# Cross-attention: softmax normalisation and PSUM evacuation redistributed among GpSimd, Vector and Scalar engines

A Trainium2 kernel in raw Bass, reviewed for correctness before it was run.

## The reference

~~~python
import numpy as np
import jax
import jax.numpy as jnp
def _softmax(x, axis=-1):
    return jax.nn.softmax(x, axis=axis)
def _gelu(x):
    return jax.nn.gelu(x, approximate=True)
def _silu(x):
    return jax.nn.silu(x)
def _sigmoid(x):
    return jax.nn.sigmoid(x)
def _layernorm(x, axis=-1, eps=1e-05):
    m = jnp.mean(x, axis=axis, keepdims=True)
    v = jnp.var(x, axis=axis, keepdims=True)
    return (x - m) / jnp.sqrt(v + eps)
def _scatter_add(tgt, idx, src, axis=0):
    return tgt.at[idx].add(src)
def _segment_sum(src, seg, n):
    return jax.ops.segment_sum(src, seg, n)
kernel_name = 'mk_decoder_postln_d1_seqx_r8_4095b5'
def setup_inputs(seed: int=0):
    np.random.seed(seed)
    _w = jnp.asarray
    def _rec_inputs():
        import jax
        import jax.numpy as jnp
        _rk = jax.random.key(seed)
        x = 0.002226 + 0.9996 * jax.random.normal(jax.random.fold_in(_rk, 1), (64, 128, 128), jnp.float32)
        _lenS = 128 - jax.random.randint(jax.random.fold_in(_rk, 7), (64,), 0, max(1, 128 // 4) + 1, jnp.int32)
        _lenS2 = 120 - jax.random.randint(jax.random.fold_in(_rk, 8), (64,), 0, max(1, 120 // 4) + 1, jnp.int32)
        _ctx_1024P = jax.random.normal(jax.random.fold_in(_rk, 11), (64, 16, 128), jnp.float32)
        _ctx_1024c = jax.random.dirichlet(jax.random.fold_in(_rk, 511), 0.3 * jnp.ones((16,), jnp.float32), (64, 120))
        _ctx_1024t = jnp.einsum('bsk,bkd->bsd', _ctx_1024c, _ctx_1024P)
        _ctx_1024t = _ctx_1024t * jax.lax.rsqrt(jnp.mean(jnp.square(_ctx_1024t)) + 1e-12) * 0.953939
        ctx_1024 = -0.000125008 + 0.999885 * (_ctx_1024t + 0.3 * jax.random.normal(jax.random.fold_in(_rk, 611), (64, 120, 128), jnp.float32))
        return (x, ctx_1024)
    x, ctx_1024 = _rec_inputs()
    def _L0_attn_setup():
        import jax, jax.numpy as jnp
        import numpy as np
        D_MODEL = 128
        N_HEADS = 16
        D_HEAD = D_MODEL // N_HEADS
        key = jax.random.key(seed)
        ks = jax.random.split(key, 5)
        B, S = (1, 256)
        x = jax.random.normal(ks[0], (B, S, D_MODEL), dtype=jnp.float32)
        lim = float(np.sqrt(6.0 / (2 * D_MODEL)))
        def w(k):
            return jax.random.uniform(k, (D_MODEL, D_MODEL), jnp.float32, -lim, lim)
        return {'x': x, 'Wq': w(ks[1]), 'bq': jnp.zeros((D_MODEL,), jnp.float32), 'Wk': w(ks[2]), 'bk': jnp.zeros((D_MODEL,), jnp.float32), 'Wv': w(ks[3]), 'bv': jnp.zeros((D_MODEL,), jnp.float32), 'Wo': w(ks[4]), 'bo': jnp.zeros((D_MODEL,), jnp.float32)}
    _L0_attn_all = _L0_attn_setup()
    _L0_attn_in = {k: v for k, v in _L0_attn_all.items() if k in ('Wq', 'bq', 'Wk', 'bk', 'Wv', 'bv', 'Wo', 'bo')}
    del _L0_attn_all
    def _L0_xattn_setup():
        import jax, jax.numpy as jnp
        import numpy as np
        EPS = 1e-05
        def layer_norm(x, g, b):
            mu = jnp.mean(x, axis=-1, keepdims=True)
            var = jnp.var(x, axis=-1, keepdims=True)
            return (x - mu) * jax.lax.rsqrt(var + EPS) * g + b
        key = jax.random.key(seed)
        ks = jax.random.split(key, 8)
        dim, heads, dim_head = (128, 16, 64)
        inner = heads * dim_head
        b, n, m = (8, 512, 64)
        s = dim ** (-0.5)
        return {'x': jax.random.normal(ks[0], (b, n, dim), jnp.float32), 'latents': jax.random.normal(ks[1], (b, m, dim), jnp.float32), 'ln_m_g': jnp.ones((dim,), jnp.float32), 'ln_m_b': jnp.zeros((dim,), jnp.float32), 'ln_l_g': jnp.ones((dim,), jnp.float32), 'ln_l_b': jnp.zeros((dim,), jnp.float32), 'Wq': jax.random.normal(ks[2], (dim, inner), jnp.float32) * s, 'Wkv': jax.random.normal(ks[3], (dim, 2 * inner), jnp.float32) * s, 'Wout': jax.random.normal(ks[4], (inner, dim), jnp.float32) * s}
    _L0_xattn_all = _L0_xattn_setup()
    _L0_xattn_in = {k: v for k, v in _L0_xattn_all.items() if k in ('ln_m_g', 'ln_m_b', 'ln_l_g', 'ln_l_b', 'Wq', 'Wkv', 'Wout')}
    del _L0_xattn_all
    def _L0_ffn_setup():
        import jax, jax.numpy as jnp
        import numpy as np
        B, S, D = (1, 256, 128)
        E, K, F = (8, 2, 176)
        NS = 2
        SCALE = 2.5
        def _swiglu_mlp(x, wg, wu, wd):
            return jax.nn.silu(x @ wg) * (x @ wu) @ wd
        key = jax.random.key(seed)
        ks = jax.random.split(key, 8)
        s = 0.02
        return {'hidden_states': jax.random.normal(ks[0], (B, S, D), jnp.float32), 'gate_w': jax.random.normal(ks[1], (E, D), jnp.float32) * s, 'w_gate': jax.random.normal(ks[2], (E, D, F), jnp.float32) * s, 'w_up': jax.random.normal(ks[3], (E, D, F), jnp.float32) * s, 'w_down': jax.random.normal(ks[4], (E, F, D), jnp.float32) * s, 'sw_gate': jax.random.normal(ks[5], (D, F * NS), jnp.float32) * s, 'sw_up': jax.random.normal(ks[6], (D, F * NS), jnp.float32) * s, 'sw_down': jax.random.normal(ks[7], (F * NS, D), jnp.float32) * s}
    _L0_ffn_all = _L0_ffn_setup()
    _L0_ffn_in = {k: v for k, v in _L0_ffn_all.items() if k in ('gate_w', 'w_gate', 'w_up', 'w_down', 'sw_gate', 'sw_up', 'sw_down')}
    del _L0_ffn_all
    return {'x': x, 'ctx_1024': ctx_1024, 'L0_attn_Wq': _L0_attn_in['Wq'], 'L0_attn_bq': _L0_attn_in['bq'], 'L0_attn_Wk': _L0_attn_in['Wk'], 'L0_attn_bk': _L0_attn_in['bk'], 'L0_attn_Wv': _L0_attn_in['Wv'], 'L0_attn_bv': _L0_attn_in['bv'], 'L0_attn_Wo': _L0_attn_in['Wo'], 'L0_attn_bo': _L0_attn_in['bo'], 'L0_xattn_ln_m_g': _L0_xattn_in['ln_m_g'], 'L0_xattn_ln_m_b': _L0_xattn_in['ln_m_b'], 'L0_xattn_ln_l_g': _L0_xattn_in['ln_l_g'], 'L0_xattn_ln_l_b': _L0_xattn_in['ln_l_b'], 'L0_xattn_Wq': _L0_xattn_in['Wq'], 'L0_xattn_Wkv': _L0_xattn_in['Wkv'], 'L0_xattn_Wout': _L0_xattn_in['Wout'], 'L0_ffn_gate_w': _L0_ffn_in['gate_w'], 'L0_ffn_w_gate': _L0_ffn_in['w_gate'], 'L0_ffn_w_up': _L0_ffn_in['w_up'], 'L0_ffn_w_down': _L0_ffn_in['w_down'], 'L0_ffn_sw_gate': _L0_ffn_in['sw_gate'], 'L0_ffn_sw_up': _L0_ffn_in['sw_up'], 'L0_ffn_sw_down': _L0_ffn_in['sw_down']}
def reference(x, ctx_1024, L0_attn_Wq, L0_attn_bq, L0_attn_Wk, L0_attn_bk, L0_attn_Wv, L0_attn_bv, L0_attn_Wo, L0_attn_bo, L0_xattn_ln_m_g, L0_xattn_ln_m_b, L0_xattn_ln_l_g, L0_xattn_ln_l_b, L0_xattn_Wq, L0_xattn_Wkv, L0_xattn_Wout, L0_ffn_gate_w, L0_ffn_w_gate, L0_ffn_w_up, L0_ffn_w_down, L0_ffn_sw_gate, L0_ffn_sw_up, L0_ffn_sw_down):
    import jax
    import jax.numpy as jnp
    def _L0_attn_ref(x, Wq, bq, Wk, bk, Wv, bv, Wo, bo):
        import jax, jax.numpy as jnp
        import numpy as np
        D_MODEL = 128
        N_HEADS = 16
        D_HEAD = D_MODEL // N_HEADS
        B, S, _ = x.shape
        H, d = (N_HEADS, D_HEAD)
        q = x @ Wq.T + bq
        k = x @ Wk.T + bk
        v = x @ Wv.T + bv
        def to_z(t):
            return t.reshape(B, S, H, d).transpose(0, 2, 1, 3).reshape(B * H, S, d)
        q = jax.nn.softplus(to_z(q))
        k = jax.nn.softplus(to_z(k))
        v = to_z(v)
        kv = jnp.cumsum(k[:, :, :, None] * v[:, :, None, :], axis=1)
        k1 = jnp.cumsum(k, axis=1)
        num = jnp.einsum('zsD,zsDe->zse', q, kv)
        den = jnp.sum(q * k1, axis=-1, keepdims=True)
        out = num / den
        out = out.reshape(B, H, S, d).transpose(0, 2, 1, 3).reshape(B, S, H * d)
        return out @ Wo.T + bo
    def _L0_xattn_ref(x, latents, ln_m_g, ln_m_b, ln_l_g, ln_l_b, Wq, Wkv, Wout):
        import jax, jax.numpy as jnp
        import numpy as np
        EPS = 1e-05
        def layer_norm(x, g, b):
            mu = jnp.mean(x, axis=-1, keepdims=True)
            var = jnp.var(x, axis=-1, keepdims=True)
            return (x - mu) * jax.lax.rsqrt(var + EPS) * g + b
        heads, dim_head = (16, 64)
        scale = dim_head ** (-0.5)
        x = layer_norm(x, ln_m_g, ln_m_b)
        lat = layer_norm(latents, ln_l_g, ln_l_b)
        b, m, _ = lat.shape
        q = lat @ Wq
        kv_input = jnp.concatenate([x, lat], axis=1)
        kv = kv_input @ Wkv
        k, v = jnp.split(kv, 2, axis=-1)
        def split_heads(t):
            return t.reshape(t.shape[0], t.shape[1], heads, dim_head).transpose(0, 2, 1, 3)
        q, k, v = (split_heads(q), split_heads(k), split_heads(v))
        dots = jnp.einsum('bhid,bhjd->bhij', q, k) * scale
        attn = jax.nn.softmax(dots, axis=-1)
        out = jnp.einsum('bhij,bhjd->bhid', attn, v)
        out = out.transpose(0, 2, 1, 3).reshape(b, m, heads * dim_head)
        return out @ Wout
    def _L0_ffn_ref(hidden_states, gate_w, w_gate, w_up, w_down, sw_gate, sw_up, sw_down):
        import jax, jax.numpy as jnp
        import numpy as np
        B, S, D = (1, 256, 128)
        E, K, F = (8, 2, 176)
        NS = 2
        SCALE = 2.5
        def _swiglu_mlp(x, wg, wu, wd):
            return jax.nn.silu(x @ wg) * (x @ wu) @ wd
        identity = hidden_states
        x = hidden_states.reshape(-1, hidden_states.shape[-1])
        T = x.shape[0]
        logits = x.astype(jnp.float32) @ gate_w.astype(jnp.float32).T
        scores = jax.nn.softmax(logits, axis=-1)
        topk_w, topk_i = jax.lax.top_k(scores, K)
        topk_w = topk_w / (topk_w.sum(-1, keepdims=True) + 1e-20) * SCALE
        combine = jnp.zeros((T, E), jnp.float32).at[jnp.arange(T)[:, None], topk_i].set(topk_w)
        g = jax.nn.silu(jnp.einsum('td,edf->etf', x, w_gate)) * jnp.einsum('td,edf->etf', x, w_up)
        expert_out = jnp.einsum('etf,efd->etd', g, w_down)
        y = jnp.einsum('te,etd->td', combine, expert_out).astype(x.dtype)
        y = y.reshape(identity.shape)
        return y + _swiglu_mlp(identity, sw_gate, sw_up, sw_down)
    x = _layernorm(x + _L0_attn_ref(x, L0_attn_Wq, L0_attn_bq, L0_attn_Wk, L0_attn_bk, L0_attn_Wv, L0_attn_bv, L0_attn_Wo, L0_attn_bo), axis=-1)
    x = _layernorm(x + _L0_xattn_ref(ctx_1024, x, L0_xattn_ln_m_g, L0_xattn_ln_m_b, L0_xattn_ln_l_g, L0_xattn_ln_l_b, L0_xattn_Wq, L0_xattn_Wkv, L0_xattn_Wout), axis=-1)
    x = _layernorm(x + _L0_ffn_ref(x, L0_ffn_gate_w, L0_ffn_w_gate, L0_ffn_w_up, L0_ffn_w_down, L0_ffn_sw_gate, L0_ffn_sw_up, L0_ffn_sw_down), axis=-1)
    return x
_drawn_inputs = setup_inputs
def setup_inputs(seed=0):
    import zlib
    import numpy as np
    out = dict(_drawn_inputs(seed))
    spreads = {'L0_attn_bq': (0.0, 0.8),
     'L0_attn_bk': (0.0, 0.8),
     'L0_attn_bv': (0.0, 0.1),
     'L0_attn_bo': (0.0, 0.1),
     'L0_xattn_ln_m_g': (1.0, 0.2),
     'L0_xattn_ln_m_b': (0.0, 0.1),
     'L0_xattn_ln_l_g': (1.0, 0.2),
     'L0_xattn_ln_l_b': (0.0, 0.1)}
    factors = {'L0_ffn_gate_w': 5.396,
     'L0_ffn_w_gate': 4.684,
     'L0_ffn_w_up': 4.676,
     'L0_ffn_w_down': 4.66,
     'L0_ffn_sw_gate': 5.935,
     'L0_ffn_sw_up': 5.901,
     'L0_ffn_sw_down': 5.943}
    for name, (base, spread) in spreads.items():
        noise = np.random.default_rng([zlib.crc32(name.encode()), seed]).standard_normal(out[name].shape)
        drawn = base * np.exp(spread * noise) if base else spread * noise
        out[name] = jnp.asarray(drawn.astype(out[name].dtype))
    for name, factor in factors.items():
        out[name] = (out[name] * factor).astype(out[name].dtype)
    return out
~~~

## The kernel before

This version passed the check below.

Parts that the change does not touch are left out, as marked.

~~~python
from contextlib import ExitStack
import concourse.bass as bass
from concourse import mybir
F32 = mybir.dt.float32
F32R = mybir.dt.float32r
ALU = mybir.AluOpType
ACT = mybir.ActivationFunctionType
AX = mybir.AxisListType.X
P = 128
EXPERTS = 8
B = 64
S = 128
D = 128
C = 120
H = 16
EPS = 1e-5
def wait(engine, semaphore, count):
    if not isinstance(count, int) or count > 0:
        engine.wait_ge(semaphore, count)
def wait_apart(engine, opened, *waits):
    waits = [(semaphore, count if isinstance(count, int) else engine.to_reg(count)) for semaphore, count in waits]
    engine.wait_ge(opened, 1)
# ... lines 23 to 36 left out
class Room:
    def __init__(self, nc, stack, tag):
        self.nc, self.stack, self.tag = nc, stack, tag
    def sbuf(self, name, shape, dtype=F32):
        return self.stack.enter_context(self.nc.sbuf_tensor(f"{self.tag}_{name}", shape, dtype))
    def psum(self, name, shape):
        return self.stack.enter_context(self.nc.psum_tensor(f"{self.tag}_{name}", shape, F32))
    def sem(self, name):
        return self.stack.enter_context(self.nc.semaphore(f"{self.tag}_{name}"))
# ... lines 46 to 61 left out
class LaterWeights:
    def __init__(self, nc, stack, gains, w_q, w_kv, w_out, gate_w, w_gate, w_up, w_down, sw_gate, sw_up, sw_down):
        room = Room(nc, stack, "w")
        I = w_q.shape[1]
        F, FS = w_gate.shape[2], sw_gate.shape[1]
        FE = EXPERTS * F
        FA = FE + FS
# ... lines 69 to 103 left out
def linear_attention(nc, X, lat, ident, tri, x, weights, biases, later):
    E = D // H
    NE = E + 1
    QK = 2 * D
    PAIRS = B // 2
    with ExitStack() as stack:
# ... lines 110 to 164 left out
        QUART = B // 4
# ... lines 166 to 187 left out
        def _(pool):
# ... lines 189 to 194 left out
            def step(t, par):
# ... lines 196 to 201 left out
                if here(s1):
                    pair = X[:, bass.ds(s1 * 2 * D, 2 * D)]
                    nc.gpsimd.tensor_tensor(pair.rearrange("p (b d) -> p b d", b=2), pair.rearrange("p (b d) -> p b d", b=2),
                                            b_o[:].unsqueeze(1).broadcast_to([P, 2, D]), ALU.add).then_inc(bias_added, 1)
                    pool.wait_ge(v_ready, s1 + 1)
                    nc.gpsimd.tensor_tensor(v[:, 1 - par], v[:, 1 - par], b_v[:].unsqueeze(1).broadcast_to([P, 2, D]),
# ... lines 208 to 219 left out
        def _(act):
# ... lines 221 to 229 left out
            act.wait_ge(wT_psum, 1)
            nc.scalar.copy(w[:], ps_t[:]).then_inc(wT_ready, 1)
            def step(t, par):
                s3, s4 = t - 3, t - 4
                if here(t):
                    act.wait_ge(xT_psum, t + 1)
                    nc.scalar.copy(turned[:, 0:2, :], ps_t[:, 0:2 * S]).then_inc(xT_ready, 1)
                def normalise(out, rows, column, ready):
                    nc.scalar.activation(out, rows, ACT.Identity, bias=shift[:, par, column:column + 1],
# ... lines 239 to 246 left out
                if here(s3):
                    act.wait_ge(aT_psum, s3 + 1)
                    nc.scalar.copy(turned[:, 2:4, :], ps_t[:, 2 * S:4 * S]).then_inc(aT_ready, 1)
                if here(t):
                    act.wait_ge(qk_psum, t + 1)
# ... lines 252 to 263 left out
                    wait(act, kv_ready, t * 2 - 2)
                    nc.scalar.copy(v[:, par].rearrange("p u d -> p (u d)"), ps_vy[:, 0:2 * D]).then_inc(v_ready, 1)
            pipelined(act, step, PAIRS, 4, 4)
        @block.vector
        def _(dve):
# ... lines 269 to 280 left out
            def step(t, par):
# ... lines 282 to 289 left out
                if here(s4):
                    dve.wait_ge(scale_ready, s4 + 1)
                    wait(dve, x1_ready, s4 * 2 - 2)
                    nc.vector.scalar_tensor_tensor(shift[:, par, :].rearrange("p (k u) -> p k u", k=2),
                                                   mom[:, par, :, 0].unsqueeze(1).broadcast_to([P, 2, 2]), -1.0,
                                                   scale[:, par, :].rearrange("p (k u) -> p k u", k=2), ALU.mult,
                                                   ALU.mult).then_inc(shift_ready, 1)
                if here(s2):
                    numerators(s2, par, 1)
                    nc.vector.tensor_tensor(prod[:, :, E].rearrange("p u h d -> p u (h d)"),
                                            ps_den[:, 0:2 * D].rearrange("p (u f) -> p u f", u=2), qk[:, par, :, 0:D],
                                            ALU.mult).then_inc(den_taken, 1)
                    dve.wait_ge(den_taken, s2 + 1)
                    wait(dve, att_ready, s2)
# ... lines 304 to 311 left out
                if here(s2):
                    dve.wait_ge(numden_ready, s2 + 1)
                    nc.vector.reciprocal(inv[:], numden[:, :, E, :]).then_inc(inv_ready, 1)
                if here(s3):
                    wait_apart(dve, b_lo_ready, (sum_ready, s3 + 1), (mom_ready, s3 * 2))
                    for u in range(2):
                        nc.vector.bn_stats(stat[:, u, :], res[:, 1 - par, u, :]).then_inc(stat_ready, 1)
                if here(s2):
                    dve.wait_ge(inv_ready, s2 + 1)
                    wait(dve, aT_psum, s2)
                    nc.vector.tensor_tensor(att[:].rearrange("p u h e -> p u e h"), numden[:, :, 0:E, :],
# ... lines 323 to 328 left out
                if here(s3):
# ... lines 330 to 332 left out
                    nc.vector.tensor_scalar(square[:, 1 - par, 2:4], mom[:, 1 - par, :, 1], 1.0 + EPS, EPS * EPS,
                                            ALU.mult, ALU.add).then_inc(square_ready, 1)
            pipelined(dve, step, PAIRS, 6, 4)
        @block.tensor
# ... lines 337 to 400 left out
def cross_attention(nc, X, lat, ctx, ident, later):
    DH = 64
    I = H * DH
    K = C + S
    KT = K // 2
    PAIRS = H // 2
    UNITS = 2 * PAIRS
    ROUNDS = B // 2
    RINGS = 4
    LEAD = 3
    GANG = 4
    GANGS = UNITS // GANG
    with ExitStack() as stack:
# ... lines 414 to 423 left out
        V = room.sbuf("V", [KT, 2, 2, 2, I // 2])
# ... lines 425 to 428 left out
        probT = room.sbuf("probT", [KT, GANG, 2, 2, S])
        outT = room.sbuf("outT", [P, GANGS, 2, 2, S])
        hsum = room.sbuf("hsum", [P, 2, D])
        stat = room.sbuf("stat", [P, 2, 6])
# ... lines 433 to 440 left out
        xnew = room.sbuf("xnew", [P, 2, D])
        ps_S = room.psum("ps_S", [P, RINGS, 512])
        ps_T = room.psum("ps_T", [P, 512])
        ps_O = room.psum("ps_O", [P, 512])
        ps_G = room.psum("ps_G", [P, 512])
        ps_V = room.psum("ps_V", [P, 512])
        ones_ready, spread_ready = room.sem("ones_ready"), room.sem("spread_ready")
        part_ready = room.sem("part_ready")
# ... lines 449 to 457 left out
        G_psum, G_hi_ready, G_lo_ready = room.sem("G_psum"), room.sem("G_hi_ready"), room.sem("G_lo_ready")
        V_psum, V_ready = room.sem("V_psum"), room.sem("V_ready")
        S_psum, max_ready, exp_ready = room.sem("S_psum"), room.sem("max_ready"), room.sem("exp_ready")
        inv_ready, prob_ready = room.sem("inv_ready"), room.sem("prob_ready")
        T_psum, probT_ready, O_psum = room.sem("T_psum"), room.sem("probT_ready"), room.sem("O_psum")
        outT_ready, y_psum = room.sem("outT_ready"), room.sem("y_psum")
        sum_ready, stat_ready, mom_ready = room.sem("sum_ready"), room.sem("stat_ready"), room.sem("mom_ready")
        half_ready, vare_ready, rstd_ready = room.sem("half_ready"), room.sem("vare_ready"), room.sem("rstd_ready")
        xnew_ready, x2_ready = room.sem("xnew_ready"), room.sem("x2_ready")
        block = stack.enter_context(nc.Block())
        def rounds(engine, body):
            body(0, 0)
            body(1, 1)
            with engine.Fori(1, ROUNDS // 2) as i:
                for parity in range(2):
                    body(i * 2 + parity, parity)
        def later_round(r):
            return not isinstance(r, int) or r > 0
        @block.sync
        def _(sp):
            def load(b, par):
                pair = bass.ds(b, 2)
                sp.dma_start(nk[0:C, par, :, 0, :], ctx[pair].rearrange("b s d -> s b d")).then_inc(ctx_loaded[par], 16)
                sp.dma_start(nk[C:KT, par, :, 0, :], lat[pair, 0:KT - C, :].rearrange("b s d -> s b d")
                             ).then_inc(lat_loaded[par], 16)
                sp.dma_start(nk[:, par, :, 1, :], lat[pair, KT - C:S, :].rearrange("b s d -> s b d")
                             ).then_inc(lat_loaded[par], 16)
            load(0, 0)
            load(2, 1)
            with sp.Fori(1, ROUNDS // 2) as i:
                for par in range(2):
                    sp.wait_ge(kT_psum, i * 2 + par - 1)
                    load(i * 4 + par * 2, par)
            for par in range(2):
                sp.wait_ge(kT_psum, ROUNDS - 1 + par)
                load(par * 2, par)
            for par in range(2):
                sp.wait_ge(ctx_loaded[par], (ROUNDS // 2 + 1) * 16)
                sp.wait_ge(lat_loaded[par], (ROUNDS // 2 + 1) * 32)
        @block.gpsimd
        def _(pool):
# ... lines 499 to 507 left out
            def context_deviation(n):
                wait_apart(pool, half_ready, (cmom_ready, n * 2 + 2))
                nc.gpsimd.tensor_scalar(cvare[:], cmom[:, :, 1], EPS, None, ALU.add).then_inc(cvare_ready, 1)
                pool.wait_ge(cvare_ready, n + 1)
                nc.gpsimd.tensor_tensor(crstd[:], cvare[:], half[0:C, :], ALU.pow).then_inc(crstd_ready, 1)
            def normalise_context(n, par, u):
                wait_apart(pool, half_ready, (crstd_ready, n + 1))
                rows = nk[0:C, par, u, 0, :]
                nc.gpsimd.tensor_scalar(rows, rows, cmom[:, u, 0:1], crstd[:, u:u + 1], ALU.subtract, ALU.mult
                                        ).then_inc(ctx_ready, 1)
            def deviation(r, u):
                n = r * 2 + u
                wait_apart(pool, half_ready, (mom_ready, n + 1))
                nc.gpsimd.tensor_scalar(vare[:, u:u + 1], mom[:, u, 1:2], EPS, None, ALU.add).then_inc(vare_ready, 1)
                pool.wait_ge(vare_ready, n + 1)
                nc.gpsimd.tensor_tensor(rstd[:, u:u + 1], vare[:, u:u + 1], half[:, 0:1], ALU.pow).then_inc(rstd_ready, 1)
            def normalise(r, u):
                n = r * 2 + u
                wait_apart(pool, half_ready, (rstd_ready, n + 1))
                nc.gpsimd.tensor_scalar(xnew[:, u, :], hsum[:, u, :], mom[:, u, 0:1], rstd[:, u:u + 1], ALU.subtract,
                                        ALU.mult).then_inc(xnew_ready, 1)
                wait_apart(pool, half_ready, (xnew_ready, n + 1))
                nc.gpsimd.tensor_copy(X[:, bass.ds(n * D, D)], xnew[:, u, :]).then_inc(x2_ready, 1)
            def weights(n, k):
                pool.wait_ge(inv_ready, n + 1)
                nc.gpsimd.tensor_tensor(prob[:, k], prob[:, k], inv[:, k].unsqueeze(2).broadcast_to([P, 2, K]), ALU.mult
                                        ).then_inc(prob_ready, 1)
            def body(r, par):
                unit = r * UNITS
                for s in range(UNITS):
                    weights(unit + s + 2, (s + 2) % RINGS)
                    if later_round(r) and s in (2, 4):
                        deviation(r - 1, s // 2 - 1)
                    if later_round(r) and s in (3, 5):
                        normalise(r - 1, s // 2 - 1)
                    if s == 6:
                        keys_hi(r + 1, 1 - par)
                    if s == 7:
                        keys_lo(r + 1, 1 - par)
                    if s == 9:
                        context_deviation(r + 2)
                    if s in (10, 11):
                        normalise_context(r + 2, par, s - 10)
            for n in range(2):
                context_deviation(n)
                for u in range(2):
                    normalise_context(n, n, u)
                if n == 0:
                    keys_hi(0, 0)
                    keys_lo(0, 0)
            built = outT[:].rearrange("p g j u q -> p (g j u q)")[:, 0:later.FE]
            view = built.rearrange("p (e f) -> p e f", f=later.F)
            nc.gpsimd.memset(built, 0.0).then_inc(ones_ready, 1)
            for k in range(2):
                pool.wait_ge(ones_ready, k + 1)
                nc.gpsimd.affine_select(out=view, in_=view, compare_op=ALU.not_equal, fill=1.0, base=-k * EXPERTS,
                                        pattern=[[-1, EXPERTS], [0, later.F]], channel_multiplier=1
                                        ).then_inc(ones_ready, 1)
            pool.wait_ge(ones_ready, 3)
            nc.gpsimd.tensor_copy(later.spread[:], built).then_inc(spread_ready, 1)
            for k in range(2):
                weights(k, k)
            pool.wait_ge(later.mlps_loaded, 64)
            for n, part in enumerate((later.gate_part, later.up_part)):
                nc.gpsimd.tensor_copy(part[0][:], later.rows[:, n, :]).then_inc(part_ready, 1)
                pool.wait_ge(part_ready, n * 2 + 1)
                nc.gpsimd.tensor_tensor(part[1][:], later.rows[:, n, :], part[0][:].bitcast(F32), ALU.subtract
                                        ).then_inc(part_ready, 1)
            rounds(pool, body)
            for u in range(2):
                deviation(ROUNDS - 1, u)
                normalise(ROUNDS - 1, u)
            pool.wait_ge(part_ready, 4)
            pool.wait_ge(spread_ready, 1)
        @block.scalar
        def _(act):
            act.wait_ge(later.attention_loaded, 48)
            nc.scalar.copy(wv_part[0][:], wkv[:, I:2 * I]).then_inc(wv_hi_ready, 1)
            for n in range(4):
                act.wait_ge(wT_psum, n + 1)
                dst = (wqT, wkT)[n // 2]
                nc.scalar.copy(dst[:, n % 2 * 4:n % 2 * 4 + 4, :], ps_S[:, n % 2, :]).then_inc(wT_ready, 1)
            for n in range(4):
                act.wait_ge(M_psum, n + 1)
                nc.scalar.mul(M_part[0][:, n // 2 * 8 + n % 2:n // 2 * 8 + n % 2 + 7:2, :], ps_S[:, 2 + n % 2, :],
                              DH ** -0.5).then_inc(M_hi_ready, 1)
            def G_hi(n, pair):
                act.wait_ge(G_psum, n + 1)
                nc.scalar.copy(G_part[0][:, pair], ps_G[:]).then_inc(G_hi_ready, 1)
            def exponentials(n, k):
                act.wait_ge(max_ready, n + 1)
                for h in range(2):
                    nc.scalar.activation(prob[:, k, h, :], ps_S[:, k, h * K:(h + 1) * K], ACT.Exp,
                                         bias=nmax[:, k, h:h + 1], accum_out=total[:, k, h:h + 1]).then_inc(exp_ready, 1)
            def body(r, par):
                unit = r * UNITS
                for s in range(UNITS):
                    exponentials(unit + s + 2, (s + 2) % RINGS)
                    act.wait_ge(T_psum, unit + s + 1)
                    nc.scalar.copy(probT[:, s % GANG], ps_T[0:KT, :]).then_inc(probT_ready, 1)
                    if s % 2 == 0:
                        ahead = s // 2 + 3
                        G_hi(r * PAIRS + ahead, ahead % 2)
            for j in range(3):
                G_hi(j, j % 2)
            for k in range(2):
                exponentials(k, k)
            rounds(act, body)
        @block.vector
        def _(dve):
            dve.wait_ge(later.gains_loaded, 64)
            def keys(n):
                dve.wait_ge(kT_psum, n + 1)
                wait(dve, kT_lo_ready, n)
                rows = ps_V[:, 0:2 * K].rearrange("p (u k) -> p u k", u=2)
                nc.vector.tensor_scalar(kT_full[:, :, 0:C], rows[:, :, 0:C], gain[:, 0:1], gain[:, 1:2], ALU.mult, ALU.add)
                nc.vector.tensor_scalar(kT_full[:, :, C:K], rows[:, :, C:K], gain[:, 2:3], gain[:, 3:4], ALU.mult, ALU.add
                                        ).then_inc(kT_ready, 1)
            def context_moments(n, par):
                wait_apart(dve, later.gains_loaded, (ctx_loaded[par], landed(n, par)), (ctx_ready, n * 2))
                for u in range(2):
                    nc.vector.bn_stats(cstat[:, u, :], nk[0:C, par, u, 0, :]).then_inc(cstat_ready, 1)
                for u in range(2):
                    wait_apart(dve, later.gains_loaded, (cstat_ready, n * 2 + u + 1))
                    nc.vector.bn_aggr(cmom[:, u, :], cstat[:, u, :]).then_inc(cmom_ready, 1)
            def G_lo(n, pair):
                dve.wait_ge(G_hi_ready, n + 1)
                nc.vector.tensor_tensor(G_part[1][:, pair].rearrange("p h u q -> p (h u q)"), ps_G[:],
                                        G_part[0][:, pair].bitcast(F32).rearrange("p h u q -> p (h u q)"), ALU.subtract
                                        ).then_inc(G_lo_ready, 1)
            def V_copy(n, hf, u, tile):
                dve.wait_ge(V_psum, n + 1)
                nc.vector.tensor_copy(V[:, hf, u, tile, :], ps_V[0:KT, :]).then_inc(V_ready, 1)
            def out_copy(n, g):
                dve.wait_ge(O_psum, n + 1)
                nc.vector.tensor_copy(outT[:, g].rearrange("p j u q -> p (j u q)"), ps_O[:]).then_inc(outT_ready, 1)
            def maxima(n, k):
                dve.wait_ge(S_psum, n + 1)
                nc.vector.tensor_reduce(nmax[:, k, :], ps_S[:, k, 0:2 * K].rearrange("p (h k) -> p h k", h=2), AX,
                                        ALU.max, negate=True).then_inc(max_ready, 1)
            def inverse(n, k):
                dve.wait_ge(exp_ready, n * 2 + 2)
                nc.vector.reciprocal(inv[:, k, :], total[:, k, :]).then_inc(inv_ready, 1)
            def residual(r):
                dve.wait_ge(y_psum, r + 1)
                wait(dve, x2_ready, r * 2)
                nc.vector.tensor_tensor(hsum[:].rearrange("p u d -> p (u d)"), ps_V[:, 0:2 * D],
                                        X[:, bass.ds(r * 2 * D, 2 * D)], ALU.add).then_inc(sum_ready, 1)
                dve.wait_ge(sum_ready, r + 1)
                for u in range(2):
                    nc.vector.bn_stats(stat[:, u, :], hsum[:, u, :]).then_inc(stat_ready, 1)
                for u in range(2):
                    wait_apart(dve, later.gains_loaded, (stat_ready, r * 2 + u + 1))
                    nc.vector.bn_aggr(mom[:, u, :], stat[:, u, :]).then_inc(mom_ready, 1)
            def body(r, par):
                unit = r * UNITS
                for s in range(UNITS):
                    j = s // 2
                    if s == 0 and later_round(r):
                        V_copy(r * 8 + 3, 0, 1, 1)
                        out_copy(r * GANGS - 1, GANGS - 1)
                    if s and s % 2 == 0:
                        k = j - 1
                        V_copy(r * 8 + 4 + k, 1 - k // 4, k % 4 // 2, k % 2)
                        if s % GANG == 0:
                            out_copy(r * GANGS + s // GANG - 1, s // GANG - 1)
                    if s == 5:
                        keys(r + 1)
                    if s % 2:
                        G_lo(r * PAIRS + j + 3, (j + 3) % 2)
                    if s == 1 and later_round(r):
                        residual(r - 1)
                    maxima(unit + s + LEAD, (s + LEAD) % RINGS)
                    inverse(unit + s + 2, (s + 2) % RINGS)
                    if s == 7:
                        context_moments(r + 2, par)
            def M_lo(n):
                dve.wait_ge(M_hi_ready, n + 1)
                heads = slice(n // 2 * 8 + n % 2, n // 2 * 8 + n % 2 + 7, 2)
                nc.vector.scalar_tensor_tensor(M_part[1][:, heads, :], ps_S[:, 2 + n % 2, :].rearrange("p (h d) -> p h d", h=4),
                                               DH ** -0.5, M_part[0][:, heads, :].bitcast(F32), ALU.mult, ALU.subtract
                                               ).then_inc(M_lo_ready, 1)
            context_moments(0, 0)
            dve.wait_ge(wv_hi_ready, 1)
            nc.vector.tensor_tensor(wv_part[1][:], wkv[:, I:2 * I], wv_part[0][:].bitcast(F32), ALU.subtract
                                    ).then_inc(wv_lo_ready, 1)
            M_lo(0)
            M_lo(1)
            keys(0)
            M_lo(2)
            M_lo(3)
            context_moments(1, 1)
            for k in range(4):
                V_copy(k, 0, k // 2, k % 2)
                if k < 2:
                    G_lo(k, k)
            maxima(0, 0)
            maxima(1, 1)
            G_lo(2, 0)
            maxima(2, 2)
            for k in range(2):
                inverse(k, k)
            rounds(dve, body)
            out_copy(ROUNDS * GANGS - 1, GANGS - 1)
            residual(ROUNDS - 1)
        @block.tensor
        def _(pe):
            def keys(n, par):
                pe.wait_ge(ctx_ready, n * 2 + 2)
                pe.wait_ge(lat_loaded[par], (n - par) * 16 + 32)
                for u in range(2):
                    for tile in range(2):
                        at = u * K + tile * KT
                        last = nc.tensor.transpose(ps_V[:, at:at + KT], nk[:, par, u, tile, :], ident[0:KT, 0:KT])
                last.then_inc(kT_psum, 1)
            pe.wait_ge(later.attention_loaded, 48)
            for n in range(4):
                if n >= 2:
                    pe.wait_ge(wT_ready, n - 1)
                src = (wq, wkv)[n // 2]
                for j in range(4):
                    jj = n % 2 * 4 + j
# ... lines 730 to 745 left out
            def make_G(pair, keys_par, j):
# ... lines 747 to 749 left out
                last.then_inc(G_psum, 1)
            def make_V(keys_par, hf, u, tile):
                split_product(nc, ps_V[0:KT, :], [k[:, keys_par, u, tile * KT:(tile + 1) * KT] for k in kT_part],
                              [w[:, hf * 512:(hf + 1) * 512] for w in wv_part]).then_inc(V_psum, 1)
            def scores(k, u, keys_par, pair):
                for h in range(2):
# ... lines 756 to 758 left out
            def output(r):
                pe.wait_ge(outT_ready, r * GANGS + GANGS)
                for u in range(2):
                    for j in range(PAIRS):
                        last = nc.tensor.matmul(ps_V[:, u * D:(u + 1) * D], outT[:, j // 2, j % 2, u, :], wo[:, j, :],
                                                start=(j == 0), stop=(j == PAIRS - 1))
                last.then_inc(y_psum, 1)
            def weighted_values(g):
                for k in range(GANG):
                    j, u = g * 2 + k // 2, k % 2
                    for tile in range(2):
                        for h in range(2):
                            last = nc.tensor.matmul(ps_O[h * DH:(h + 1) * DH, k * S:(k + 1) * S],
                                                    V[:, j // 4, u, tile, (j % 4 * 2 + h) * DH:(j % 4 * 2 + h + 1) * DH],
                                                    probT[:, k, h, tile, :], start=(tile == 0), stop=(tile == 1))
                last.then_inc(O_psum, 1)
            def body(r, par):
                unit = r * UNITS
                for s in range(UNITS):
                    j, u = s // 2, s % 2
                    pe.wait_ge(prob_ready, unit + s + 1)
                    if s or later_round(r):
                        pe.wait_ge(probT_ready, unit + s)
                    for h in range(2):
                        for tile in range(2):
                            at = (h * 2 + tile) * S
                            last = nc.tensor.transpose(ps_T[0:KT, at:at + S], prob[:, s % RINGS, h, tile * KT:(tile + 1) * KT],
                                                       ident[:])
                    last.then_inc(T_psum, 1)
                    ahead = (s + LEAD) // 2
                    if u:
                        pe.wait_ge(G_lo_ready, r * PAIRS + ahead + 1)
                    scores((s + LEAD) % RINGS, (s + LEAD) % 2, par if ahead < PAIRS else 1 - par, ahead % 2)
                    if u == 0:
                        ahead = j + 3
                        pe.wait_ge(G_lo_ready, r * PAIRS + ahead)
                        if s == 10:
                            pe.wait_ge(kT_lo_ready, r + 2)
                        make_G(ahead % 2, par if ahead < PAIRS else 1 - par, ahead % PAIRS)
                    if s == 0 and later_round(r):
                        pe.wait_ge(V_ready, r * 8 + 4)
                        output(r - 1)
                    if s == 4:
                        pe.wait_ge(V_ready, r * 8 + 4 + 2)
                        keys(r + 1, 1 - par)
                    if u:
                        if s == 1 and later_round(r):
                            pe.wait_ge(sum_ready, r)
                        elif s == 5:
                            pe.wait_ge(kT_ready, r + 2)
                        else:
                            pe.wait_ge(V_ready, r * 8 + 4 + j)
                        if s == 9:
                            pe.wait_ge(kT_lo_ready, r + 2)
                        make_V(par if j < 4 else 1 - par, 1 - j // 4, j % 4 // 2, j % 2)
                    if s % GANG == GANG - 1:
                        g = s // GANG
                        pe.wait_ge(probT_ready, unit + s + 1)
                        if g % 2 == 0:
                            pe.wait_ge(V_ready, r * 8 + 4 + g * 2)
                        if g or later_round(r):
                            pe.wait_ge(outT_ready, r * GANGS + g)
                        weighted_values(g)
            pe.wait_ge(kT_lo_ready, 1)
            for k in range(4):
                if k:
                    pe.wait_ge(V_ready, k)
                make_V(0, 0, k // 2, k % 2)
                if k < 2:
# ... lines 828 to 835 left out
            rounds(pe, body)
            pe.wait_ge(V_ready, ROUNDS * 8 + 3)
            output(ROUNDS - 1)
GROUP = 4
TOKENS = GROUP * S
GROUPS = B // GROUP
ROUTE_SCALE = 2.5
def experts(nc, X, ident, later, out):
    FE, FA = later.FE, later.FA
    NB = later.blocks
    NE = later.expert_blocks
    TOP = -16.0
    ROUTE_AT = 8
    STEPS = 21
    LAG = 3
    RING = 7
    assert FE % P == 0 and NB % 2 == 0 and NB % RING == 0
    rows_of = [min(P, FA - n * P) for n in range(NB)]
    with ExitStack() as stack:
# ... lines 855 to 917 left out
        def _(pool):
# ... lines 919 to 929 left out
            def step(t, par):
                s1, s2 = t - 1, t - 2
                for n in range(NB):
# ... lines 933 to 936 left out
                    if n == 4 and here(s2):
                        wait_apart(pool, half_ready, (mom_ready, (s2 + 1) * GROUP))
                        nc.gpsimd.tensor_scalar(vare[:], mom[:, :, 1], EPS, None, ALU.add).then_inc(vare_ready, 1)
                        pool.wait_ge(vare_ready, s2 + 1)
                        nc.gpsimd.tensor_tensor(rstd[:], vare[:], half[:], ALU.pow).then_inc(rstd_ready, 1)
                    if n in (5, 7, 9, 11) and here(s2):
                        k = (n - 5) // 2
                        wait_apart(pool, half_ready, (rstd_ready, s2 + 1), (stored[par], landed(s2, par) - 16))
                        nc.gpsimd.tensor_scalar(result[:, par, k, :], hsum[:, k, :], mom[:, k, 0:1], rstd[:, k:k + 1],
                                                ALU.subtract, ALU.mult).then_inc(result_ready, 1)
            run(pool, step)
        @block.scalar
        def _(act):
            act.wait_ge(gw_psum, 1)
            nc.scalar.copy(gw_part[0][:], ps_m[:, 0:EXPERTS]).then_inc(gw_hi_ready, 1)
            act.wait_ge(zero_ready, 1)
            def down_hi():
                act.wait_ge(later.down_loaded, 48)
                nc.scalar.copy(down_part[0][:, 0:NB - 1, :], later.down[:, 0:NB - 1, :]).then_inc(down_hi_ready, 1)
                nc.scalar.copy(down_part[0][0:rows_of[-1], NB - 1, :], later.down[0:rows_of[-1], NB - 1, :]
                               ).then_inc(down_hi_ready, 1)
            def hidden_hi(s, n):
# ... lines 959 to 961 left out
                else:
                    act.wait_ge(act_ready, s * NB + n + 1)
                nc.scalar.copy(hidden_part[0][0:rows, n % RING, :], hidden[0:rows, n % 2, :]).then_inc(hidden_hi_ready, 1)
            def step(t, par):
                s1, s2 = t - 1, t - 2
                for n in range(NB):
                    if n == LAG and here(s2):
                        act.wait_ge(y_psum, s2 + 1)
                        nc.scalar.copy(yT[:], ps_y[:]).then_inc(yT_ready, 1)
                    if here(s1):
                        act.wait_ge(gate_psum, s1 * NB + n + 1)
# ... lines 973 to 979 left out
                    if n == 0 and here(s1):
                        act.wait_ge(c_psum, s1 + 1)
                        nc.scalar.copy(cT[0:2 * EXPERTS, 1 - par, :], ps_m[0:2 * EXPERTS, :]).then_inc(cT_ready, 1)
                    if n == 1 and here(t):
                        act.wait_ge(x_psum, t + 1)
                        nc.scalar.copy(xT_part[0][:, par, :], ps_m[:]).then_inc(hi_ready, 1)
                    if n == 4 and here(t):
                        act.wait_ge(logitT_psum, t + 1)
                        nc.scalar.copy(logitT[:], ps_m[0:EXPERTS, :]).then_inc(logitT_ready, 1)
                    if n == 6 and here(t):
                        act.wait_ge(shifted_ready, t + 1)
# ... lines 991 to 995 left out
        def _(dve):
# ... lines 997 to 1034 left out
            def step(t, par):
                s1, s2 = t - 1, t - 2
                for n in range(NB):
# ... lines 1038 to 1040 left out
                    if here(s1):
# ... lines 1042 to 1047 left out
                        nc.vector.tensor_tensor(first[0:rows, n % 2, :], silu[0:rows, n % 2, :], ps_up[0:rows, n % 2, :],
                                                ALU.mult).then_inc(act_ready, 1)
                        if n < NE:
                            dve.wait_ge(act_ready, s1 * NB + n + 1)
                            dve.wait_ge(spread_psum, s1 * NE + n + 1)
                            wait(dve, hidden_lo_ready, s1 * NB + n - 1)
                            nc.vector.tensor_tensor(hidden[:, n % 2, :], act_up[:, n % 2, :],
                                                    ps_c[:, n % 2, :], ALU.mult).then_inc(scaled_ready, 1)
                    if n == 3 and here(s2):
                        dve.wait_ge(back_psum, s2 + 1)
# ... lines 1058 to 1092 left out
        def _(pe):
# ... lines 1094 to 1105 left out
            def spread_weights(s, n, par):
                pe.wait_ge(cT_ready, s + 1)
                wait(pe, scaled_ready, s * NE + n - 1 if n else s * NE)
                nc.tensor.matmul(ps_c[:, n % 2, :], spread[:, n * P:(n + 1) * P], cT[:, par, :], start=True, stop=True
                                 ).then_inc(spread_psum, 1)
            def step(t, par):
                s1, s2 = t - 1, t - 2
                for n in range(NB):
# ... lines 1114 to 1138 left out
                    if n == LAG and here(s2):
                        pe.wait_ge(yT_ready, s2 + 1)
                        wait(pe, lo_ready, s2 + 3 if not isinstance(s2, int) else min(s2 + 3, GROUPS))
                        for k in range(GROUP):
                            last = nc.tensor.transpose(ps_m[:, k * D:(k + 1) * D], yT[:, k * S:(k + 1) * S], ident[:])
# ... lines 1144 to 1162 left out
def decoder(nc, x, ctx, Wq, bq, Wk, bk, Wv, bv, Wo, bo, m_g, m_b, l_g, l_b, xWq, xWkv, xWout,
            gate_w, w_gate, w_up, w_down, sw_gate, sw_up, sw_down, out):
    lat = nc.dram_tensor("latents", (B, S, D), F32, kind="Internal").ap()
    with ExitStack() as stack:
        X = stack.enter_context(nc.sbuf_tensor("X", [P, B * D], F32))
        ident = stack.enter_context(nc.sbuf_tensor("ident", [P, P], F32))
        tri = stack.enter_context(nc.sbuf_tensor("tri", [P, P], F32))
# ... lines 1170 to 1175 left out
INPUTS = ["x", "ctx_1024", "L0_attn_Wq", "L0_attn_bq", "L0_attn_Wk", "L0_attn_bk", "L0_attn_Wv", "L0_attn_bv",
# ... lines 1177 to 1179 left out
def kernel(**inputs):
# ... lines 1181 to 1185 left out
    for name in INPUTS:
        a = np.ascontiguousarray(inputs[name])
        arrays[f"in_{name}"] = a
        args.append(nc.dram_tensor(f"in_{name}", a.shape, mybir.dt.from_np(a.dtype), kind="ExternalInput").ap())
    args.append(nc.dram_tensor("out_dram", (B, S, D), F32, kind="ExternalOutput").ap())
# ... lines 1191 to 1194 left out
~~~

## The change

The change rebalances the steady-state loop of `cross_attention`. The multiplication of each probability tile by its inverse row sum leaves GpSimd and becomes two per-partition `tensor_scalar` operations on the Vector engine, directly after the reciprocal. The copies of `ps_V` and `ps_O` out of PSUM move from the Vector engine to the Scalar engine to make room. GpSimd keeps the layer norms, the key splitting and the one-off construction of the expert spread matrix.

~~~diff
--- before.py
+++ after.py
@@ -527,16 +527,10 @@
                 nc.gpsimd.tensor_scalar(xnew[:, u, :], hsum[:, u, :], mom[:, u, 0:1], rstd[:, u:u + 1], ALU.subtract,
                                         ALU.mult).then_inc(xnew_ready, 1)
                 wait_apart(pool, half_ready, (xnew_ready, n + 1))
                 nc.gpsimd.tensor_copy(X[:, bass.ds(n * D, D)], xnew[:, u, :]).then_inc(x2_ready, 1)
-            def weights(n, k):
-                pool.wait_ge(inv_ready, n + 1)
-                nc.gpsimd.tensor_tensor(prob[:, k], prob[:, k], inv[:, k].unsqueeze(2).broadcast_to([P, 2, K]), ALU.mult
-                                        ).then_inc(prob_ready, 1)
             def body(r, par):
-                unit = r * UNITS
                 for s in range(UNITS):
-                    weights(unit + s + 2, (s + 2) % RINGS)
                     if later_round(r) and s in (2, 4):
                         deviation(r - 1, s // 2 - 1)
                     if later_round(r) and s in (3, 5):
                         normalise(r - 1, s // 2 - 1)
@@ -564,10 +558,8 @@
                                         pattern=[[-1, EXPERTS], [0, later.F]], channel_multiplier=1
                                         ).then_inc(ones_ready, 1)
             pool.wait_ge(ones_ready, 3)
             nc.gpsimd.tensor_copy(later.spread[:], built).then_inc(spread_ready, 1)
-            for k in range(2):
-                weights(k, k)
             pool.wait_ge(later.mlps_loaded, 64)
             for n, part in enumerate((later.gate_part, later.up_part)):
                 nc.gpsimd.tensor_copy(part[0][:], later.rows[:, n, :]).then_inc(part_ready, 1)
                 pool.wait_ge(part_ready, n * 2 + 1)
@@ -593,8 +585,14 @@
                               DH ** -0.5).then_inc(M_hi_ready, 1)
             def G_hi(n, pair):
                 act.wait_ge(G_psum, n + 1)
                 nc.scalar.copy(G_part[0][:, pair], ps_G[:]).then_inc(G_hi_ready, 1)
+            def V_copy(n, hf, u, tile):
+                act.wait_ge(V_psum, n + 1)
+                nc.scalar.copy(V[:, hf, u, tile, :], ps_V[0:KT, :]).then_inc(V_ready, 1)
+            def out_copy(n, g):
+                act.wait_ge(O_psum, n + 1)
+                nc.scalar.copy(outT[:, g].rearrange("p j u q -> p (j u q)"), ps_O[:]).then_inc(outT_ready, 1)
             def exponentials(n, k):
                 act.wait_ge(max_ready, n + 1)
                 for h in range(2):
                     nc.scalar.activation(prob[:, k, h, :], ps_S[:, k, h * K:(h + 1) * K], ACT.Exp,
@@ -604,16 +602,26 @@
                 for s in range(UNITS):
                     exponentials(unit + s + 2, (s + 2) % RINGS)
                     act.wait_ge(T_psum, unit + s + 1)
                     nc.scalar.copy(probT[:, s % GANG], ps_T[0:KT, :]).then_inc(probT_ready, 1)
+                    if s % GANG == 0 and (s or later_round(r)):
+                        out_copy(r * GANGS + s // GANG - 1, (s // GANG - 1) % GANGS)
                     if s % 2 == 0:
                         ahead = s // 2 + 3
                         G_hi(r * PAIRS + ahead, ahead % 2)
-            for j in range(3):
-                G_hi(j, j % 2)
+                    else:
+                        k = s // 2
+                        V_copy(r * 8 + 4 + k, 1 - k // 4, k % 4 // 2, k % 2)
+            for k in range(4):
+                V_copy(k, 0, k // 2, k % 2)
+                if k < 2:
+                    G_hi(k, k)
             for k in range(2):
+                if k:
+                    G_hi(2, 0)
                 exponentials(k, k)
             rounds(act, body)
+            out_copy(ROUNDS * GANGS - 1, GANGS - 1)
         @block.vector
         def _(dve):
             dve.wait_ge(later.gains_loaded, 64)
             def keys(n):
@@ -634,21 +642,19 @@
                 dve.wait_ge(G_hi_ready, n + 1)
                 nc.vector.tensor_tensor(G_part[1][:, pair].rearrange("p h u q -> p (h u q)"), ps_G[:],
                                         G_part[0][:, pair].bitcast(F32).rearrange("p h u q -> p (h u q)"), ALU.subtract
                                         ).then_inc(G_lo_ready, 1)
-            def V_copy(n, hf, u, tile):
-                dve.wait_ge(V_psum, n + 1)
-                nc.vector.tensor_copy(V[:, hf, u, tile, :], ps_V[0:KT, :]).then_inc(V_ready, 1)
-            def out_copy(n, g):
-                dve.wait_ge(O_psum, n + 1)
-                nc.vector.tensor_copy(outT[:, g].rearrange("p j u q -> p (j u q)"), ps_O[:]).then_inc(outT_ready, 1)
             def maxima(n, k):
                 dve.wait_ge(S_psum, n + 1)
                 nc.vector.tensor_reduce(nmax[:, k, :], ps_S[:, k, 0:2 * K].rearrange("p (h k) -> p h k", h=2), AX,
                                         ALU.max, negate=True).then_inc(max_ready, 1)
-            def inverse(n, k):
+            def weights(n, k):
                 dve.wait_ge(exp_ready, n * 2 + 2)
                 nc.vector.reciprocal(inv[:, k, :], total[:, k, :]).then_inc(inv_ready, 1)
+                dve.wait_ge(inv_ready, n + 1)
+                for h in range(2):
+                    nc.vector.tensor_scalar(prob[:, k, h, :], prob[:, k, h, :], inv[:, k, h:h + 1], None, ALU.mult
+                                            ).then_inc(prob_ready, 1)
             def residual(r):
                 dve.wait_ge(y_psum, r + 1)
                 wait(dve, x2_ready, r * 2)
                 nc.vector.tensor_tensor(hsum[:].rearrange("p u d -> p (u d)"), ps_V[:, 0:2 * D],
@@ -662,24 +668,16 @@
             def body(r, par):
                 unit = r * UNITS
                 for s in range(UNITS):
                     j = s // 2
-                    if s == 0 and later_round(r):
-                        V_copy(r * 8 + 3, 0, 1, 1)
-                        out_copy(r * GANGS - 1, GANGS - 1)
-                    if s and s % 2 == 0:
-                        k = j - 1
-                        V_copy(r * 8 + 4 + k, 1 - k // 4, k % 4 // 2, k % 2)
-                        if s % GANG == 0:
-                            out_copy(r * GANGS + s // GANG - 1, s // GANG - 1)
                     if s == 5:
                         keys(r + 1)
                     if s % 2:
                         G_lo(r * PAIRS + j + 3, (j + 3) % 2)
                     if s == 1 and later_round(r):
                         residual(r - 1)
                     maxima(unit + s + LEAD, (s + LEAD) % RINGS)
-                    inverse(unit + s + 2, (s + 2) % RINGS)
+                    weights(unit + s + 2, (s + 2) % RINGS)
                     if s == 7:
                         context_moments(r + 2, par)
             def M_lo(n):
                 dve.wait_ge(M_hi_ready, n + 1)
@@ -696,20 +694,17 @@
             keys(0)
             M_lo(2)
             M_lo(3)
             context_moments(1, 1)
-            for k in range(4):
-                V_copy(k, 0, k // 2, k % 2)
-                if k < 2:
-                    G_lo(k, k)
+            for k in range(2):
+                G_lo(k, k)
             maxima(0, 0)
             maxima(1, 1)
             G_lo(2, 0)
             maxima(2, 2)
             for k in range(2):
-                inverse(k, k)
+                weights(k, k)
             rounds(dve, body)
-            out_copy(ROUNDS * GANGS - 1, GANGS - 1)
             residual(ROUNDS - 1)
         @block.tensor
         def _(pe):
             def keys(n, par):
@@ -775,9 +770,9 @@
             def body(r, par):
                 unit = r * UNITS
                 for s in range(UNITS):
                     j, u = s // 2, s % 2
-                    pe.wait_ge(prob_ready, unit + s + 1)
+                    pe.wait_ge(prob_ready, (unit + s) * 2 + 2)
                     if s or later_round(r):
                         pe.wait_ge(probT_ready, unit + s)
                     for h in range(2):
                         for tile in range(2):
~~~

## The check

The check is the build for the chip, then a run in the instruction-level simulator with its race detector on. The run must end, and the outputs must be finite and agree with the reference within bounds. The ways it can end:

A. it passes
B. a data race: two accesses to the same memory (SBUF, PSUM or DRAM) that nothing orders, a PSUM bank conflict among them
C. a semaphore race: a wait that different increments can meet, or an increment or clear that is not ordered with a wait and can change what the wait sees
D. deadlock or hang: instructions wait on each other for ever, whether the build finds the cycle, the simulator stops, or the run times out
E. NaN or inf turns up in an output or on the way
F. wrong values: finite, but they differ from the reference by more than the check allows
G. a read of memory that was never written or still holds another tile's data, or an access out of bounds
H. the build refuses the kernel: no space, an operand or instruction that the hardware rules do not allow, or a check of the builder such as low-precision accumulation
I. the chip stops the program with an error

## The review, before the run

**Least trusted: `outT` as scratch on GpSimd.** GpSimd builds the spread matrix inside `outT`: `built = outT[:].rearrange(...)[:, 0:later.FE]`. It runs a memset and two `affine_select` there, then reads the result with `tensor_copy(later.spread[:], built)`. FE = 8 × 176 = 1408 of `outT`'s 2048 columns, so it covers gangs 0 and 1 and most of gang 2 (512 columns each).

The other writer is `out_copy(0, 0)`, now on ScalarE at s=4 of round 0, gated only by `act.wait_ge(O_psum, n + 1)`.

Before the change, GpSimd issued `weights(0, 0)` after that `tensor_copy`. PE waited on `prob_ready` before any transpose. The path was spread copy → GpSimd `weights` → `prob_ready` → PE → `O_psum` → `out_copy`, so moving `weights` removes the edge.

Possible replacement edges:
- `spread_ready` is waited on only by GpSimd itself, at the end of its block. No wait on it appears in the ScalarE or VectorE code, and both are shown in full.
- `prob_ready` now comes from VectorE. Its round-0 inputs before O_psum=1 are `exp_ready`, `S_psum` and `G_hi_ready`, none from GpSimd.
- PE's `kT_lo_ready` 1 comes from `keys_lo(0, 0)`, issued before the memset.
- PE's `ctx_ready` 4 at s=4 comes from `normalise_context(1, ...)`, also before the memset, and s=4 is already past `weighted_values(0)` at s=3.
- The first GpSimd signal issued after the spread copy that PE needs is `kT_lo_ready` 2, at s=9.

O_psum reaches 1 at s=3 and 2 at s=7. So `out_copy(0, 0)` and `out_copy(1, 1)` are unordered against the memset, both selects and the copy. Gang 2 comes at s=11, after s=9, and is covered. Favourable timing may hide this in values, but it is still a conflict with no ordering. An unseen PE wait on `spread_ready` in the omitted prologue lines could close it.

**Checked and found safe**
- `prob_ready`: two increments per unit against `(unit + s) * 2 + 2`; all come from VectorE.
- `prob`, `total`, `inv` rings of four: reciprocal → `inv_ready` → scale → `prob_ready` → PE transpose → `T_psum` → the next `exponentials` on that slot.
- `V_copy` indices: at s=2k+1 it copies n = 8r+4+k. The old carry-over `V_copy(r*8+3, 0, 1, 1)` equals k=7 of the previous round.
- `V` reuse: half 1 is rewritten from s=1, after the previous round's gang 3. Half 0 is rewritten from s=9, after gang 1 at s=7.
- `ps_V`: ScalarE reads it for V, VectorE for keys and the residual. PE separates them through `V_ready`, `kT_ready` and `sum_ready`.
- Tail: PE waits for `V_ready` ROUNDS*8+3 although ScalarE now makes one more copy. `output` also waits for the last `outT_ready`, which ScalarE issues after that copy.
- `ps_O`: `weighted_values(g)` waits for `outT_ready` r*4+g; ScalarE supplies it at s=0, 4, 8 and 12.
- GpSimd without its per-step pacing: `kT_part` is still protected by PE's `keys(r + 1)`, reached through `kT_ready`. `xnew` and `hsum` are protected by `x2_ready` and `mom_ready`.
- Progress in the prologue: `exponentials(0)` needs `maxima(0)`, which precedes `G_lo(2)`, so moving `G_hi(2, 0)` behind it makes no cycle.
- Progress in the loop: at s=1 ScalarE's `V_copy` waits for PE, which waits for `residual`. That needs `G_hi` and `out_copy` from ScalarE's s=0. At s=5, VectorE's `keys` needs only PE's s=4.
- Shapes and numerics: `ps_V[0:KT]` is 124×512 into a matching V slot. The in-place fp32 scale with a [P,1] scalar is legal and computes the same product.

Chances: A 8%, B 84%, C 1%, D 3%, E 0.5%, F 1.5%, G 1%, H 0.8%, I 0.2%.
Forecast: B.

## The result

The version failed with a data race.

~~~text
RaceCondition: Single-core race (core 0)
WRITE(x_outT) without proper synchronization with prior op READ(x_outT) which is Pool instruction #187, but this WRITE is only synchronized with Pool instructions through #179.
Prior Instruction I-1269 :  PL TensorCopy wait:S[x_ones_ready]>=3 out=[dt.float32r@w_spread_set:[[1408, 128], [1, 1408]]] in=[dt.float32@x_outT_set:[[2048, 128], [1, 1408]]]  update:S[x_spread_ready]++1
Current Instruction I-1566 : ACT TensorCopy wait:S[x_O_psum]>=1 out=[dt.float32@x_outT_set:[[2048, 128], [1, 512]]] in=[dt.float32@x_ps_O_set:[[512, 128], [1, 512]]]  update:S[x_outT_ready]++1
~~~

## The repair

A later version passed the same check. Against the failing version:

~~~diff
--- before.py
+++ after.py
@@ -613,18 +613,19 @@
                         V_copy(r * 8 + 4 + k, 1 - k // 4, k % 4 // 2, k % 2)
             for k in range(4):
                 V_copy(k, 0, k // 2, k % 2)
                 if k < 2:
                     G_hi(k, k)
             for k in range(2):
                 if k:
                     G_hi(2, 0)
                 exponentials(k, k)
+            act.wait_ge(spread_ready, 1)
             rounds(act, body)
             out_copy(ROUNDS * GANGS - 1, GANGS - 1)
         @block.vector
         def _(dve):
             dve.wait_ge(later.gains_loaded, 64)
             def keys(n):
                 dve.wait_ge(kT_psum, n + 1)
                 wait(dve, kT_lo_ready, n)
                 rows = ps_V[:, 0:2 * K].rearrange("p (u k) -> p u k", u=2)
~~~

## Why

**The shared buffer.** `outT` has two uses in `cross_attention`. GpSimd borrows it as scratch: `built = outT[:].rearrange("p g j u q -> p (g j u q)")[:, 0:later.FE]`. A memset and two `affine_select` fill it, and `nc.gpsimd.tensor_copy(later.spread[:], built)` reads it. The tool shows that read covering 1408 of the 2048 columns of each partition. Each `out_copy` later writes one gang of 512 columns into the same tensor.

**The lost order.** Before the change GpSimd issued `weights(0, 0)` after the spread copy, and PE's first transpose of `prob` waited for its `prob_ready`. No weighted product, and so no `O_psum`, could come before the copy. That edge was a by-product of where `weights` ran. The change moves `weights` to VectorE, so `prob_ready` no longer carries that order.

**The event.** In round 0 the ScalarE body reaches s=4 and calls `out_copy(r * GANGS + s // GANG - 1, ...)` with n=0, gang 0. It waits for `O_psum` >= 1, the wait in the message, and writes 512 columns of `outT`. PE gives that increment at s=3. By then the latest GpSimd signal visible in PE's path is `kT_lo_ready` 1, from `keys_lo(0, 0)`.

The printed GpSimd code issues eight operations after `keys_lo(0, 0)`, up to and including the spread copy:
- two in `context_deviation(1)`;
- two in `normalise_context`;
- one memset;
- two `affine_select`;
- the copy itself.

The message says #187 is the prior read and the write is ordered only through #179, a difference of eight. The fit assumes that separate waits are not numbered and that `keys_lo` ends with its increment. The lines of `keys_lo` are left out.

The message names the copy only. By the same code the memset and the selects are unordered against this write too, and so is gang 1, whose `O_psum` comes at s=7. Gang 2 is covered, because PE waits for `kT_lo_ready` 2 at s=9 and GpSimd gives it in its round 0 body, after the copy.

**The repair.** One line does it: `act.wait_ge(spread_ready, 1)` before `rounds(act, body)`. The spread copy increments `spread_ready` and itself waits for `ones_ready` >= 3, so the wait covers the memset and both selects as well. In the printed code after the change, every write of `outT` outside that scratch use is in ScalarE's `out_copy`, all after this wait. The real dependency is now stated at the engine that writes, so this cures the race and does not merely silence the check. The repair has no other changed line, and the repaired version passed.

**Not settled.** The runs do not show whether the values would have come out wrong. The message stops at this conflict, so the claims about the memset, the selects and gang 1 rest on the code alone.

## On a chip

It could do harm on a chip: if GpSimd ran late, ScalarE would overwrite the scratch before `later.spread` was copied, or the memset and selects would overwrite attention output. The Trainium skill's "Trainium Architecture — The Big Picture" says the engines run independently and that unsynchronised access to the same memory is a real hazard. Nothing shown tells whether real timing would bring the two together.

## The review in hindsight

The forecast was right, and the review named the same pair of instructions that the tool reported. The deciding step was to treat the moved `weights` as an edge that disappeared: "so moving `weights` removes the edge." It then tested five possible replacements, by which engines give them and wait on them and by their place in code order: `spread_ready`, `prob_ready`, `kT_lo_ready` 1, `ctx_ready` 4 and `kT_lo_ready` 2.

It also separated gangs 0 and 1 from gang 2 by the step at which PE meets `kT_lo_ready` 2. It left open a PE wait on `spread_ready` in lines left out, and the message closes that doubt.

One small omission did no harm. Its list of VectorE's inputs covers round 0 only and leaves out the prologue's `context_moments(1, 1)`, which waits for `ctx_ready` 2. That signal comes from `normalise_context(0, ...)`, issued before the memset, so it orders nothing here.

## What to carry to other kernels

When an operation moves from one engine to another, list everything its old engine issued before it: its semaphore may have been the only thing ordering that earlier work against the consumer. Look first at tensors borrowed as scratch during set-up, and find the wait that stands between the last scratch read and the first real write. A semaphore that only its own engine waits on, as `spread_ready` was in the printed code, does not by itself hold back another engine.
